# A change to a kernel

A Trainium2 kernel in raw Bass. Each change is traced through the code before it is run; then its result is given, and at the end why.

## The inputs

The reference program's inputs, by name, type and shape:

~~~text
L0_attn_x: float32 [4, 512, 128]
L0_attn_norm_w: float32 [128]
L0_attn_norm_b: float32 [128]
L0_attn_in_proj_w: float32 [772, 128]
L0_attn_conv_w: float32 [512, 4]
L0_attn_conv_b: float32 [512]
L0_attn_dt_bias: float32 [4]
L0_attn_A_log: float32 [4]
L0_attn_D: float32 [4]
L0_attn_rms_w: float32 [256]
L0_attn_out_proj_w: float32 [128, 256]
L0_ffn_gate_w: float32 [8, 128]
L0_ffn_w1: float32 [8, 128, 128]
L0_ffn_b1: float32 [8, 128]
L0_ffn_w2: float32 [8, 128, 128]
L0_ffn_b2: float32 [8, 128]
L0_ffn_w3: float32 [8, 128, 128]
L0_ffn_b3: float32 [8, 128]
L0_ffn_sw1: float32 [256, 128]
L0_ffn_sw2: float32 [256, 128]
L0_ffn_sw3: float32 [128, 256]
L0_c: float32 [4, 128]
L0_wmod: float32 [128, 768]
L1_attn_W_q: float32 [128, 128]
L1_attn_W_k: float32 [128, 128]
L1_attn_W_v: float32 [128, 128]
L1_attn_W_o: float32 [128, 128]
L1_ffn_Wr: float32 [128, 8]
L1_ffn_W1: float32 [8, 128, 512]
L1_ffn_W2: float32 [8, 512, 128]
L1_c: float32 [4, 128]
L1_wmod: float32 [128, 768]
~~~

## The kernel

This version passes the check below. Parts that the changes do not touch are left out, as marked.

~~~python
from contextlib import ExitStack
import concourse.bass as bass
from concourse import mybir
F32 = mybir.dt.float32
BF16 = mybir.dt.bfloat16
ALU = mybir.AluOpType
ACT = mybir.ActivationFunctionType
AX_X = mybir.AxisListType.X
P = 128
B, S, D = 4, 512, 128
TPB = S // P
NT = B * TPB
NTOK = B * S
# ... lines 14 to 16 left out
E0, E1 = 8, 8
HID = 512
NH, DK = 16, 8
QG = NH // 4
PIECES = 6
KR = PIECES * DK
KM = KR + 3
HALF = 64
NBLK = NT + E1 - 1
VW = DK + 1
ATT_SCALE = float(DK) ** -0.5
DENSE = B * E0
# ... lines 29 to 35 stand in the diff
SPREADS = 4
ROW = D + 4
PACKS = {
# ... lines 39 to 50 left out
def offsets(fields):
    out, at = {}, 0
    for name, width in fields:
        out[name] = (at, at + width)
        at += width
    return out, at
def adaln_kernel(nc, x_in, mod_in, mixw_in, moe0_in, attn_in, moe1_in, const_in, bconst_in, kones_in, out):
    with ExitStack() as ctx:
# ... lines 59 to 61 left out
        def sem(name):
            if name not in sems:
                sems[name] = ctx.enter_context(nc.semaphore(name))
            return sems[name]
        ps = ctx.enter_context(nc.psum_tensor("ps", [P, 8, 512], F32))
        w = {}
        packed = {}
# ... lines 69 to 79 left out
        ident, identb = w["ident"], w["identb"]
        x = sb("x", [P, NT, D])
        rows = sb("rows", [P, NT, ROW])
        xn = rows[:, :, 0:D]
        hT = sb("hT", [P, NTOK])
        siluc = sb("siluc", [P, 8])
        modT = sb("modT", [P, 6, 2, B])
# ... lines 87 to 97 left out
        ARENA = 31328
        KAUG = ARENA - NH // 2 * S
        VA = KAUG - 2 * TPB * NH * 32
        arena = sb("arena", [P, ARENA])
        class Area:
            def __init__(self, room, size):
                self.room, self.size, self.at = room, size, 0
            def take(self, n, dt=F32):
                words = n if dt == F32 else n // 2
                v = self.room[:, self.at:self.at + words]
                self.at += words
                assert self.at <= self.size, self.at
                return v if dt == F32 else v.bitcast(dt)
        ar = Area(arena, ARENA)
# ... lines 112 to 140 left out
        ar = Area(arena, ARENA)
        off, total = offsets(PACKS["moe1"])
        packed["moe1"] = ar.take(total)
        for name, (lo, hi) in off.items():
            w[name] = packed["moe1"][:, lo:hi]
        later = ar.at
# ... lines 147 to 168 stand in the diff
        mres = ar.take(16).rearrange("p (q j) -> p q j", q=4)
        mpc = ar.take(2 * 48, BF16).rearrange("p (k q j i) -> p k q j i", k=2, q=4, j=4)
        mT = ar.take(2 * S, BF16).rearrange("p (k t) -> p k t", k=2)
        used = Area(packed["mod"], offsets(PACKS["mod"])[1])
        ot = used.take(S)
        rden = ar.take(16).rearrange("p (q j) -> p q j", q=4)
# ... lines 175 to 180 stand in the diff
        xb = ar.take(NBLK * ROW).rearrange("p (j d) -> p j d", d=ROW)
        xT = ar.take(2 * P).rearrange("p (k s) -> p k s", k=2)
        gs = ar.take(2 * HID).rearrange("p (k h) -> p k h", k=2)
        w1 = ar.take(2 * HID).rearrange("p (k h) -> p k h", k=2)
# ... lines 185 to 202 left out
        RING = 3
# ... lines 204 to 213 left out
        ring = []
        units, at_slot, maxima_done = [], [], [0]
# ... lines 216 to 222 left out
            return [bj for bj, at_it in ROPE_AT.items() if at_it == it and i == (1 if bj[1] == 2 else 5)]
        def parts_at(it):
# ... lines 225 to 234 stand in the diff
                        ring.append((("mx", it + 2, n), ("mx", 16 * (it + 2) + maxima_done[n + 1])))
                if i == 2 and 0 <= it + 1 < 16:
                    ring.append((("mT", it + 1), ("mT", it + 2)))
                if i == 3 and 0 <= it - 1:
                    ring.append((("oT", it - 1), ("at", it)))
                if i == 5 and it >= 4 and it % 4 == 0:
                    ring.append((("aT", it // 4 - 1), ("aT", it // 4)))
                if i == 7 and it >= 4 and it % 4 == 0:
                    ring.append((("ao", it // 4 - 1), ("x3", it // 4)))
                for b, j in ropes_at(it, i):
# ... lines 245 to 254 stand in the diff
                if ((0, 0, 0, 1, 1, 2), (0, 1, 2, 0, 1, 0))[a][c] == i:
                    queue.dma_start(qkd[b, a, :, :, c].rearrange("r h d t -> (r h) d t"), pc[:, a, i, :])\
                        .then_inc(sem(f"parts_out{a}" if b < 2 else "parts_late"), 16)
        def relayout(queue, name, b, r):
            for a in range(2):
                if r.start == 0 and b < 2:
                    queue.wait_ge(sem(f"parts_out{a}"), 16 * PIECES * (b + 1))
                elif r.start == 0:
                    queue.wait_ge(sem("parts_late"), 2 * 16 * PIECES * (b - 1))
                aug = (qaug, kaug)[a]
                for hh in range(2):
                    queue.dma_start(aug[HALF * hh:HALF * hh + KR, b % 2, r, :],
                                    qkd[b, a, r, hh].rearrange("r c d t -> (c d) r t")).then_inc(sem(name), 16)
        @block.sync
        def _(sp):
            sp.dma_start(x[:, :, :], x_in).then_inc(sem("ld_x"), 16)
            sp.dma_start(packed["mod"][:, :], mod_in).then_inc(sem("ld_mod"), 16)
            sp.dma_start(packed["const"][:, :], const_in).then_inc(sem("ld_const"), 16)
            sp.dma_start(packed["mixw"][:, :], mixw_in).then_inc(sem("ld_mixw"), 16)
            sp.dma_start(bconst[:, :], bconst_in).then_inc(sem("ld_bconst"), 16)
            sp.dma_start(packed["moe0"][:, :], moe0_in).then_inc(sem("ld_moe0"), 16)
            sp.dma_start(packed["attn"][:, :], attn_in).then_inc(sem("ld_attn"), 16)
            sp.wait_ge(sem("pool_const"), 3)
# ... lines 278 to 284 stand in the diff
            for i in range(DENSE):
                n, e = divmod(i, E0)
                if i >= SPREADS:
                    sp.wait_ge(sem("xm"), i - SPREADS + 1)
# ... lines 289 to 304 stand in the diff
                if g == 0 and b >= 2:
                    sp.wait_ge(sem("pv"), 4 * QG * (b - 1))
                for j in range(4):
# ... lines 308 to 313 stand in the diff
                sp.dma_start(xb[:, js, :], slots[:, js, :]).then_inc(sem(f"ld_moe1_{c}"), 16)
            sp.wait_ge(sem("returned"), 16 * NBLK)
            for b in range(B):
                sp.dma_start(yt[:, TPB * b:TPB * (b + 1), :], tokens_y[1 + b * S:1 + (b + 1) * S, :]
                             .rearrange("(t p) d -> p t d", p=P)).then_inc(sem(f"ld_moe1_{b}"), 16)
            for b in (1, 0, 2, 3):
# ... lines 320 to 323 left out
                ts = slice(TPB * b, TPB * (b + 1))
                sp.dma_start(out[:, ts, :], x[:, ts, :]).then_inc(sem("stored"), 16)
            sp.wait_ge(sem("stored"), 16 * B)
        def ln_stats(v, k, src, b):
            for t in range(TPB * b, TPB * (b + 1)):
                v.bn_stats(st[:, k, t, :], src[:, t, :]).then_inc(sem("ln_stats"), 1)
        def ln_moments(v, k, b):
            v.wait_ge(sem("ln_stats"), NT * k + TPB * (b + 1))
            for t in range(TPB * b, TPB * (b + 1)):
                v.bn_aggr(mv[:, k, t, :], st[:, k, t, :]).then_inc(sem("ln_moments"), 1)
        def ln_rstd(pool, k, b):
            ts = slice(TPB * b, TPB * (b + 1))
            pool.wait_ge(sem("ln_moments"), NT * k + TPB * (b + 1))
            if k == 0:
                pool.tensor_scalar(nmean[:, ts], mv[:, k, ts, 0], -1.0, None, ALU.mult)
            pool.tensor_scalar(rs[:, k, ts], mv[:, k, ts, 1], EPS, None, ALU.add).then_inc(sem("ln_var"), 1)
            pool.wait_ge(sem("ln_var"), B * k + b + 1)
            pool.tensor_tensor(rs[:, k, ts], rs[:, k, ts], neghalf[:, ts], ALU.pow).then_inc(sem("ln_rstd"), 1)
        def ln_apply(v, k, src, dst, b):
            v.wait_ge(sem("ln_rstd"), B * k + b + 1)
            for t in range(TPB * b, TPB * (b + 1)):
                v.tensor_scalar(dst[:, t, :], src[:, t, :], mv[:, k, t, 0:1], rs[:, k, t:t + 1],
                                ALU.subtract, ALU.mult).then_inc(sem("ln_out"), 1)
        def combine(engine, b, weighted, done, n):
            ts = slice(TPB * b, TPB * (b + 1))
# ... lines 349 to 353 left out
        def _(pool):
# ... lines 355 to 365 left out
            for i in range(NT + 3):
# ... lines 367 to 375 left out
                    pool.tensor_tensor(Dx[:, k], x3, w["D"].unsqueeze(2).to_broadcast([P, HEADS, HP]),
                                       ALU.mult).then_inc(sem("Dx"), 1)
# ... lines 378 to 391 left out
                if 0 <= i - 3:
                    t = i - 3
                    pool.wait_ge(sem("o_gated"), t + 1)
# ... lines 395 to 404 stand in the diff
                else:
                    pool.wait_ge(sem("yacc"), i)
                pool.tensor_tensor(yacc[:, ts], yacc[:, ts], pr[:, i % 2, :], ALU.add).then_inc(sem("yacc"), 1)
# ... lines 408 to 413 left out
                elif i == 11:
                    pool.wait_ge(sem("ld_attn"), 16)
# ... lines 416 to 446 stand in the diff
                pool.tensor_copy(mpc[:, k, :, :, 0], mx[:, k]).then_inc(sem("m_parts"), 1)
                pool.wait_ge(sem("m_parts"), 4 * s + 1)
                pool.tensor_tensor(mres[:, :, :], mx[:, k], mpc[:, k, :, :, 0], ALU.subtract).then_inc(sem("m_parts"), 1)
                pool.wait_ge(sem("m_parts"), 4 * s + 2)
                pool.tensor_copy(mpc[:, k, :, :, 1], mres[:, :, :]).then_inc(sem("m_parts"), 1)
                pool.wait_ge(sem("m_parts"), 4 * s + 3)
                pool.tensor_tensor(mpc[:, k, :, :, 2], mres[:, :, :], mpc[:, k, :, :, 1], ALU.subtract)\
                    .then_inc(sem("m_parts"), 1)
            def router_input(b, step):
                ts = slice(TPB * b, TPB * (b + 1))
# ... lines 457 to 460 left out
                    pool.wait_ge(sem("ln_out"), NT * 3 + TPB * (b + 3))
# ... lines 462 to 469 left out
            def late_relayout(b, g):
                pool.wait_ge(sem("pv"), 4 * (QG * (b - 2) + g + 1))
# ... lines 472 to 482 stand in the diff
                    b, a = parts_at(it)
                    rest(2 * b + a)
                    parts_out(pool, b, a, 0)
# ... lines 486 to 507 left out
                pool.wait_ge(sem("pr"), DENSE + j + 1)
# ... lines 509 to 515 left out
        def _(act):
# ... lines 517 to 519 left out
                act.wait_ge(sem("ln_rstd"), b + 1)
# ... lines 521 to 534 left out
            def mixer_in(b):
                act.wait_ge(sem("xnT_ps"), b + 1)
                act.activation(hT[:, b * S:(b + 1) * S], ps[:, 6 + b % 2, :], ACT.Identity,
                               scale=w["norm_w"], bias=w["norm_b"]).then_inc(sem("hT"), 1)
            mixer_in(0)
            mixer_in(1)
            def to_tokens(b):
                for c in range(3):
# ... lines 543 to 545 left out
                    ts = slice(TPB * b, TPB * (b + 1))
# ... lines 547 to 583 left out
            def hT_evac(k, layer, scale, bias, bank=6, sequences=range(B)):
                for b in sequences:
                    act.wait_ge(sem("xnT_ps"), B * (k - 1) + b + 1)
                    act.activation(hT[:, b * S:(b + 1) * S], ps[:, bank + b % 2, :], ACT.Identity,
                                   scale=modT[:, scale, layer, b:b + 1], bias=modT[:, bias, layer, b:b + 1])\
                        .then_inc(sem("hT"), 1)
# ... lines 590 to 628 left out
                    act.wait_ge(sem("sg"), j - 1)
                act.activation(gT[:, j % 2, :], ps[:, 2 + j % 2, :], ACT.Silu).then_inc(sem("sh"), 1)
            def shared_done(n):
                act.wait_ge(sem("z_acc"), 2 * (n + 1))
                act.activation(yacc[:, n * S:(n + 1) * S], ps[:, Z_BANK[n], :], ACT.Identity).then_inc(sem("z_sb"), 1)
# ... lines 634 to 640 left out
            for j in range(3, 8):
                shared_silu(j)
# ... lines 643 to 661 stand in the diff
                    act.wait_ge(sem("parts_late"), 2 * 16 * PIECES)
                elif b >= 1:
                    act.wait_ge(sem(f"parts_out{a}"), 16 * PIECES * b)
                act.activation(pc[:, a, 0, :], qk[:, a, :], ACT.Identity).then_inc(sem("part_hi"), 1)
            def part_mid(b, a):
                act.wait_ge(sem("res"), 2 * b + a + 1)
                act.activation(pc[:, a, 1, :], qk[:, a, :], ACT.Identity).then_inc(sem("part_mid"), 1)
            def probs(u):
# ... lines 670 to 675 left out
                act.activation(pt[:, u % 4, :, 0:n], ps[:, 4 + 2 * k:6 + 2 * k, 0:n], ACT.Exp,
                               scale=ATT_SCALE).then_inc(sem("probs"), 1)
            def values(b):
                k = ring_read(act, "va", b)
                act.wait_ge(sem("va_clear"), 2 * TPB + 1)
                if b >= 2:
# ... lines 682 to 702 stand in the diff
                        s = it - 1
                        act.wait_ge(sem("pv"), 4 * (s + 1))
                        if s >= 1:
                            act.wait_ge(sem("at"), s)
                        act.activation(ot[:, :], ps[:, 3, :], ACT.Identity).then_inc(sem("ot"), 1)
# ... lines 708 to 714 left out
                    if i == 5 and it >= 4 and it % 4 == 0:
                        k = ring_read(act, "aT", it // 4 - 1)
                        act.activation(aT[:, :], ps[:, k, :], ACT.Identity).then_inc(sem("aT"), 1)
                    if parts_at(it) and i == 3:
                        part_hi(*parts_at(it))
                    if parts_at(it) and i == 5:
                        part_mid(*parts_at(it))
# ... lines 722 to 728 stand in the diff
            for j in range(NBLK):
                act.wait_ge(sem("p1_ps"), DENSE + j + 1)
                if j >= 2:
                    act.wait_ge(sem("p2_ps"), DENSE + j - 1)
                act.activation(gs[:, j % 2, :], ps[:, j % 2, :], ACT.Gelu).then_inc(sem("h1"), 1)
        @block.vector
        def _(v):
# ... lines 736 to 755 left out
            v.tensor_scalar(g, g, 2.0, None, ALU.mult).then_inc(sem("modT"), 1)
            v.tensor_scalar(modT[:, 1:5:3], modT[:, 1:5:3], 1.0, None, ALU.add).then_inc(sem("modT"), 1)
            for i in range(B + 4):
                if i < B:
                    b, ts = i, slice(TPB * i, TPB * (i + 1))
                    if b < 2:
                        v.wait_ge(sem("ln_out"), TPB * (b + 1))
# ... lines 763 to 767 left out
                if 0 <= i - 1 < B:
                    b, ts = i - 1, slice(TPB * (i - 1), TPB * i)
# ... lines 770 to 928 left out
                v.wait_ge(sem("sh"), j + 1)
# ... lines 930 to 933 left out
                    .then_inc(sem("sg"), 1)
# ... lines 935 to 979 left out
                    v.wait_ge(sem("p3_ps"), i - 1)
# ... lines 981 to 983 left out
                    .then_inc(sem("xm"), 1)
            def mask(i):
                e = i % E0
                v.wait_ge(sem("p3_ps"), i + 1)
                v.wait_ge(sem("hot"), i + 1)
                v.scalar_tensor_tensor(out=s3[:, i % 2, :], in0=ps[:, 4 + i % 2, :], scalar=w["b3"][:, e:e + 1],
                                       in1=s3[:, i % 2, :], op0=ALU.add, op1=ALU.mult).then_inc(sem("s3"), 1)
            def product(i):
                e = i % E0
                v.wait_ge(sem("p2_ps"), i + 1)
                v.wait_ge(sem("s3"), i + 1)
                if i >= 2:
# ... lines 996 to 1001 stand in the diff
                    weigh(i + 1)
                if i < 32:
# ... lines 1004 to 1041 stand in the diff
                    v.wait_ge(sem("x3"), b + 1)
                    ln_stats(v, 4, x, b)
                elif step == 1:
# ... lines 1045 to 1047 left out
                elif step == 3:
                    v.wait_ge(sem("ln_out"), NT * 3 + TPB * (b + 3))
# ... lines 1050 to 1052 left out
                else:
                    v.wait_ge(sem("h4_scaled"), b + 1)
# ... lines 1055 to 1075 stand in the diff
                o4 = ps[:, k, :].rearrange("p (q j d) -> p q j d", q=4, j=4)
                if s >= 1:
                    v.wait_ge(sem("at"), s)
# ... lines 1079 to 1082 left out
                v.tensor_tensor(at[:, :, 4 * g:4 * g + 4, :], o4[:, :, :, 0:DK],
                                rden[:, :, :].unsqueeze(3).to_broadcast([P, 4, 4, DK]), ALU.mult).then_inc(sem("at"), 1)
            def attn_out(b):
                k = ring_read(v, "ao", b)
# ... lines 1087 to 1098 stand in the diff
                    if i == 3 and 0 <= it - 1:
                        o_norm(it - 1)
# ... lines 1101 to 1153 left out
                        v.wait_ge(sem("p1_ps"), DENSE + j - 1)
# ... lines 1155 to 1160 left out
                    v.wait_ge(sem("p2_ps"), DENSE + j + 1)
                    v.tensor_copy(ys[:, j, :], ps[:, 6 + j % 2, 0:D]).then_inc(sem("pr"), 1)
# ... lines 1163 to 1170 left out
        def _(pe):
# ... lines 1172 to 1179 left out
            pe.wait_ge(sem("modT"), 2)
# ... lines 1181 to 1192 left out
            def transposes(k, b, bank=6):
                pe.wait_ge(sem("ln_out"), NT * (k - 1) + TPB * (b + 3))
                if b >= 2:
                    pe.wait_ge(sem("hT"), B * (k - 1) + b - 1)
                for i in range(TPB):
                    mm = pe.transpose(ps[:, bank + b % 2, i * P:(i + 1) * P], xn[:, TPB * b + i, :], ident)
                mm.then_inc(sem("xnT_ps"), 1)
# ... lines 1200 to 1215 left out
                pe.wait_ge(sem("hT"), b + 1)
# ... lines 1217 to 1240 left out
                    pe.wait_ge(sem("hT"), B)
# ... lines 1242 to 1328 left out
                        pe.wait_ge(sem("hT"), B * (k - 1) + b)
# ... lines 1330 to 1333 left out
            def shared_in(j, bank):
                n, i = divmod(j, 2)
                ts = slice(n * S, (n + 1) * S)
                pe.wait_ge(sem("hT"), B + n + 1)
                if j >= 2:
                    pe.wait_ge(sem("sh"), j - 1)
                    pe.wait_ge(sem("sg"), j - 1)
# ... lines 1341 to 1346 left out
                pe.wait_ge(sem("sg"), j + 1)
                if n >= 2 and i == 0:
                    pe.wait_ge(sem("z_sb"), n - 1)
# ... lines 1350 to 1357 left out
                pe.wait_ge(sem("hT"), B + b + 1)
# ... lines 1359 to 1378 left out
            def expert_out(i):
                e = i % E0
                pe.wait_ge(sem("h1"), i + 1)
                if i >= 2:
# ... lines 1383 to 1431 stand in the diff
                    t = TPB * b + i
                    mm = pe.matmul(ps[:, k, i * P:(i + 1) * P], hT[:, t * P:(t + 1) * P], w["wv"], start=True,
                                   stop=True)
                mm.then_inc(sem("ring_ps"), 1)
            def scores(s, i):
                b, g = divmod(s, QG)
                if b >= 2 and i == 0:
                    pe.wait_ge(sem("aug_group"), 64 * (QG * (b - 2) + g + 1))
                elif g == 0 and i == 0:
                    pe.wait_ge(sem(f"aug_first{b}"), 128)
                elif b == 0 and g == 1 and i == 0:
                    pe.wait_ge(sem("aug0"), 64)
                k = ring_bank("mx", s, i)
                col = 0
                for qt, j in units[i]:
                    n = P * (qt + 1)
                    lo = HALF * (j % 2)
                    mm = pe.matmul(ps[:, k, col:col + n],
                                   qaug[lo:lo + KR, b % 2, 2 * g + j // 2, qt * P:(qt + 1) * P],
# ... lines 1451 to 1456 stand in the diff
                for qt in range(4):
                    mm = pe.transpose(ps[0:12, k, 64 * qt:64 * (qt + 1)].bitcast(BF16),
                                      mpc[:, s % 2, qt].rearrange("p j i -> p (j i)"), identb)
                mm.then_inc(sem("ring_ps"), 1)
            def scores_T(u):
# ... lines 1462 to 1469 left out
                for qh in range(2):
                    for hh in range(2):
                        bank, lo = 4 + 2 * (u % 2) + hh, HALF * hh
# ... lines 1473 to 1475 left out
                for hh in range(2):
                    bank, lo = 4 + 2 * (u % 2) + hh, HALF * hh
# ... lines 1478 to 1499 left out
                mm.then_inc(sem("ring_ps"), 1)
            def a_T(b):
                pe.wait_ge(sem("at"), 4 * (b + 1))
# ... lines 1503 to 1505 left out
                mm.then_inc(sem("ring_ps"), 1)
            def attn_out(b):
                pe.wait_ge(sem("aT"), b + 1)
                pe.wait_ge(sem("wog"), 1)
                k = ring_bank("ao", b)
                for qt in range(4):
# ... lines 1512 to 1526 stand in the diff
                            scores(it + 2, u)
                    if 0 <= it < 16:
# ... lines 1529 to 1538 left out
                        attn_out(it // 4 - 1)
                    for b, j in ropes_at(it, i):
# ... lines 1541 to 1548 stand in the diff
            pe.matmul(ps[:, 7, 0:NT * E1], w["tri"], hot, start=True, stop=True)
            pe.matmul(ps[:, 7, NT * E1:2 * NT * E1], ones[:, :], hot, start=True, stop=True).then_inc(sem("rank_ps"), 1)
# ... lines 1551 to 1565 left out
                    pe.wait_ge(sem("w1"), j + 1)
                    if j >= 2:
                        pe.wait_ge(sem("h1"), DENSE + j - 1)
# ... lines 1569 to 1571 left out
                    mm.then_inc(sem("p1_ps"), 1)
                if 0 <= i - 1 < NBLK:
                    j = i - 1
                    pe.wait_ge(sem("h1"), DENSE + j + 1)
                    if j >= 2:
                        pe.wait_ge(sem("pr"), DENSE + j - 1)
# ... lines 1578 to 1582 left out
                    mm.then_inc(sem("p2_ps"), 1)
def shape_constants():
# ... lines 1585 to 1590 left out
    cos = np.cos(ang)[:, d // 2].T
    sin = np.sin(ang)[:, d // 2].T * np.where(d % 2 == 0, -1.0, 1.0)[:, None]
    mask = np.zeros((P, 4 * P), np.float32)
# ... lines 1594 to 1666 left out
~~~

## The check

Each version is built for the chip and then run in the instruction-level simulator with its race detector on. The run must end, and the outputs must be finite and agree with the reference within bounds. A version can fail by a data race, a semaphore race, a deadlock, NaN or inf, wrong values, a read of memory that it has not written, or a refusal by the build. The simulator fills memory that was never written with NaN and refuses most reads of bytes that still belong to an earlier tile.

## Change 1, to the kernel above

~~~diff
--- before.py
+++ after.py
@@ -29,7 +29,6 @@
 NEG = -1e30
 MOD1_BANK = (5, 6, 7, 1)
 Z_BANK = (6, 0, 6, 0)
-Y0T_BANK = (0, 1, 6, 7)
 ROUTE0, ROUTE1 = 17, 22
 CHOSEN = 2.0 ** -120
 SHARED_AT = (4, 9, 14)
@@ -147,22 +146,18 @@
         rt = ar.take(12 * NT * 8).rearrange("p (i t e) -> p i t e", i=12, e=8)
         wT = sb("wT", [P, P])
         by_expert = rt[:, 6].rearrange("p t e -> p (t e)")
-        wb = ar.take(SPREADS * S).rearrange("p (k t) -> p k t", k=SPREADS)
-        xm = ar.take(2 * S).rearrange("p (k t) -> p k t", k=2)
-        gT = ar.take(4 * S).rearrange("p (k t) -> p k t", k=4)
-        s3 = ar.take(2 * S).rearrange("p (k t) -> p k t", k=2)
-        pr = ar.take(2 * S).rearrange("p (k t) -> p k t", k=2)
-        yacc = ar.take(NTOK)
-        assert ar.at <= VA
+        low = Area(arena, later)
+        yacc = low.take(NTOK)
+        xm = low.take(2 * S).rearrange("p (k t) -> p k t", k=2)
+        gT = low.take(2 * S).rearrange("p (k t) -> p k t", k=2)
+        wb = low.take(SPREADS * S).rearrange("p (k t) -> p k t", k=SPREADS)
+        s3 = low.take(2 * S).rearrange("p (k t) -> p k t", k=2)
+        pr = low.take(2 * S).rearrange("p (k t) -> p k t", k=2)
         wtop = sb("wtop", [P, NT])
         ar.at = later
         qaug = ar.take(2 * 8 * S, BF16).rearrange("p (k a t) -> p k a t", k=2, a=8)
         kaug = arena[:, KAUG:ARENA].bitcast(BF16).rearrange("p (k a t) -> p k a t", k=2, a=NH // 2)
         va = arena[:, VA:KAUG].rearrange("p (k t h d) -> p k t h d", k=2, t=TPB, h=NH)
-        used = Area(packed["moe0"], offsets(PACKS["moe0"])[1])
-        ropet = used.take(4 * S).rearrange("p (k t) -> p k t", k=4)
-        qk = used.take(2 * S).rearrange("p (k t) -> p k t", k=2)
-        junk = used.take(2 * S, BF16).rearrange("p (k t) -> p k t", k=2)
         pc = ar.take(6 * S, BF16).rearrange("p (a i t) -> p a i t", a=2, i=3)
         pt = ar.take(4 * 2 * S).rearrange("p (k a t) -> p k a t", k=4, a=2)
         mx = ar.take(2 * 16).rearrange("p (k q j) -> p k q j", k=2, q=4)
@@ -175,6 +170,9 @@
         at = ar.take(TPB * D).rearrange("p (q h d) -> p q h d", q=TPB, h=NH)
         aT = used.take(S)
         wog = used.take(B * D).rearrange("p (b d) -> p b d", b=B)
+        ropet = ar.take(4 * S).rearrange("p (k t) -> p k t", k=4)
+        qk = ar.take(2 * S).rearrange("p (k t) -> p k t", k=2)
+        junk = ar.take(2 * S, BF16).rearrange("p (k t) -> p k t", k=2)
         assert ar.at <= VA
         ar.at = later
         ar.take(12 * NT * 8)
@@ -225,10 +223,20 @@
             return {3: (2, 0), 4: (2, 1), 7: (3, 0), 8: (3, 1)}.get(it + 1)
         def ring_projection(b, j):
             ring.append(((("rope", b, j), ("rope", 4 * b + j + 1)) if j < 4 else (("va", b), ("va", b + 1))))
-        for b in (0, 1):
-            for j in range(5):
-                ring_projection(b, j)
-        for it in range(-2, 17):
+        for r in range(E0, DENSE):
+            n, k = r // E0 - 1, r % E0
+            if k == 2:
+                ring.append((("y0T", n), ("x2", n + 1)))
+            if k == 4:
+                ring.append((("x3T", n), ("hT", 2 * B + n + 1)))
+            if n < 2:
+                for j in {5: (0, 1), 6: (2, 3), 7: (4,)}.get(k, ()):
+                    ring_projection(n, j)
+            if r >= DENSE - 8:
+                for u in at_slot[r - DENSE + 8]:
+                    ring.append((("mx", 0, u), ("mx", maxima_done[u + 1])))
+        RING_MAIN = len(ring)
+        for it in range(-1, 17):
             for i in range(8):
                 if it + 2 < 16:
                     for n in at_slot[i]:
@@ -245,10 +253,21 @@
                     ring_projection(b, j)
                 if it in (4, 8) and i == 6:
                     ring_projection((it + 4) // 4, 4)
+                if (it, i) == (0, 1):
+                    ring.append((("y0T", B - 1), ("x2", B)))
+                if (it, i) == (3, 1):
+                    ring.append((("x3T", B - 1), ("hT", 3 * B)))
         ring_at = {item: n for n, (item, _) in enumerate(ring)}
+        def bank_of(n):
+            return n % 2 if n < RING_MAIN else (n - RING_MAIN) % RING
+        def ring_free(pe, bank, n):
+            earlier = [m for m in range(n) if bank_of(m) == bank]
+            if earlier:
+                reader, count = ring[earlier[-1]][1]
+                pe.wait_ge(sem(reader), count)
         def ring_read(engine, *item):
             engine.wait_ge(sem("ring_ps"), ring_at[item] + 1)
-            return ring_at[item] % RING
+            return bank_of(ring_at[item])
         def parts_out(queue, b, a, i):
             queue.wait_ge(sem(("part_hi", "part_mid", "parts")[i]), 2 * b + a + 1)
             for c in range(PIECES):
@@ -278,7 +297,10 @@
             sp.dma_start(slots_x.rearrange("(j p) d -> p j d", p=P), zeros[:, :].unsqueeze(1)
                          .to_broadcast([P, NBLK, ROW])).then_inc(sem("slots_clear"), 16)
             sp.wait_ge(sem("x1"), NT)
-            sp.dma_start(packed["moe1"][:, :], moe1_in).then_inc(sem("ld_moe1"), 16)
+            for k in range(2):
+                for hh in range(2):
+                    sp.dma_start(kaug[HALF * hh + KR:HALF * hh + KM, k, :, :], kones_in)\
+                        .then_inc(sem("aug_first0"), 16)
             sp.wait_ge(sem("wT"), 1)
             sp.dma_start(wd.rearrange("e (t p) -> (e t) p", p=P), wT[:, :]).then_inc(sem("weights_out"), 16)
             sp.wait_ge(sem("weights_out"), 16)
@@ -289,16 +311,13 @@
                     sp.wait_ge(sem("hot"), i - SPREADS + 1)
                 sp.dma_start(wb[:, i % SPREADS, :], wd[e:e + 1, n * S:(n + 1) * S].to_broadcast([P, S]))\
                     .then_inc(sem(f"spread{i % SPREADS}"), 16)
-            for k in range(2):
-                for hh in range(2):
-                    sp.dma_start(kaug[HALF * hh + KR:HALF * hh + KM, k, :, :], kones_in)\
-                        .then_inc(sem("aug_first0"), 16)
-            for b in range(2):
-                for i in range(3):
-                    parts_out(sp, b, 0, i)
-                    parts_out(sp, b, 1, i)
-                relayout(sp, f"aug_first{b}", b, slice(0, 2))
-                relayout(sp, ("aug0", "aug_first1")[b], b, slice(2, 8))
+                if i in (22, DENSE - 1):
+                    b = int(i > 22)
+                    for part in range(3):
+                        parts_out(sp, b, 0, part)
+                        parts_out(sp, b, 1, part)
+                    relayout(sp, f"aug_first{b}", b, slice(0, 2))
+                    relayout(sp, ("aug0", "aug_first1")[b], b, slice(2, 8))
             for s in range(NT):
                 sp.wait_ge(sem("mT"), s + 1)
                 b, g = divmod(s, QG)
@@ -308,6 +327,11 @@
                     lo = HALF * (j % 2) + KR
                     sp.dma_start(qaug[lo:lo + 3, b % 2, 2 * g + j // 2, :], mT[3 * j:3 * j + 3, s % 2, :])\
                         .then_inc(sem(f"m_rows{s % 2}"), 16)
+                if s in (2, 4, 6, 8):
+                    if s == 2:
+                        sp.wait_ge(sem("x2"), B)
+                    cs = slice((s // 2 - 1) * later // 4, s // 2 * later // 4)
+                    sp.dma_start(packed["moe1"][:, cs], moe1_in[:, cs]).then_inc(sem("ld_moe1"), 16)
             sp.wait_ge(sem("scattered"), 16 * NT)
             slots = slots_x.rearrange("(j p) d -> p j d", p=P)
             for c, js in enumerate(BLOCK_GROUPS):
@@ -395,10 +419,35 @@
                     pool.tensor_tensor(x[:, t, :], x[:, t, :], o[:, t % 2, :], ALU.add).then_inc(sem("x1"), 1)
                 if i >= 9 and i % TPB == 1:
                     ln_rstd(pool, 2, i // TPB - 2)
+            def rotate(i):
+                a = i % 2
+                pool.wait_ge(sem("rope"), 2 * (i + 1))
+                if i >= 2:
+                    pool.wait_ge(sem("parts"), i - 1)
+                pool.tensor_tensor(qk[:, a, :], ropet[:, 2 * a, :], ropet[:, 2 * a + 1, :], ALU.add)\
+                    .then_inc(sem("qk"), 1)
+            def rest(i):
+                a = i % 2
+                pool.wait_ge(sem("part_hi"), i + 1)
+                pool.tensor_tensor(qk[:, a, :], qk[:, a, :], pc[:, a, 0, :], ALU.subtract).then_inc(sem("res"), 1)
+            def last_part(i):
+                a = i % 2
+                pool.wait_ge(sem("part_mid"), i + 1)
+                pool.tensor_tensor(pc[:, a, 2, :], qk[:, a, :], pc[:, a, 1, :], ALU.subtract).then_inc(sem("parts"), 1)
             ln_rstd(pool, 2, B - 1)
             for i in range(32):
                 n, e = divmod(i, E0)
                 ts = slice(n * S, (n + 1) * S)
+                if n >= 1 and e == 2:
+                    ln_rstd(pool, 3, n - 1)
+                if 1 <= n < 3 and e in (5, 6):
+                    rotate(2 * (n - 1) + e - 5)
+                if 1 <= n < 3 and e == 7:
+                    rest(2 * (n - 1))
+                if n >= 2 and e == 0:
+                    rest(2 * (n - 2) + 1)
+                if n >= 2 and e in (1, 2):
+                    last_part(2 * (n - 2) + e - 1)
                 pool.wait_ge(sem("pr"), i + 1)
                 if e == 0:
                     pool.wait_ge(sem("z_sb"), n + 1)
@@ -416,31 +465,6 @@
                     pool.wait_ge(sem("mod0"), 2 * B)
                     pool.tensor_tensor(wog[:, :, :], mod1[:, :, 0:D], w["wo"].unsqueeze(1).to_broadcast([P, B, D]),
                                        ALU.mult).then_inc(sem("wog"), 1)
-            def rotate(i):
-                a = i % 2
-                pool.wait_ge(sem("rope"), 2 * (i + 1))
-                if i >= 2:
-                    pool.wait_ge(sem("parts"), i - 1)
-                pool.tensor_tensor(qk[:, a, :], ropet[:, 2 * a, :], ropet[:, 2 * a + 1, :], ALU.add)\
-                    .then_inc(sem("qk"), 1)
-            def rest(i):
-                a = i % 2
-                pool.wait_ge(sem("part_hi"), i + 1)
-                pool.tensor_tensor(qk[:, a, :], qk[:, a, :], pc[:, a, 0, :], ALU.subtract).then_inc(sem("res"), 1)
-            def last_part(i):
-                a = i % 2
-                pool.wait_ge(sem("part_mid"), i + 1)
-                pool.tensor_tensor(pc[:, a, 2, :], qk[:, a, :], pc[:, a, 1, :], ALU.subtract).then_inc(sem("parts"), 1)
-            ln_rstd(pool, 3, 0)
-            ln_rstd(pool, 3, 1)
-            rotate(0)
-            rotate(1)
-            rest(0)
-            rest(1)
-            last_part(0)
-            last_part(1)
-            ln_rstd(pool, 3, 2)
-            ln_rstd(pool, 3, 3)
             def max_parts(s):
                 k = s % 2
                 pool.wait_ge(sem("mx"), 16 * (s + 1))
@@ -472,11 +496,10 @@
                 if b > 2 or g > 0:
                     pool.wait_ge(sem("aug_group"), 64 * (QG * (b - 2) + g))
                 relayout(pool, "aug_group", b, slice(2 * g, 2 * g + 2))
-            for stage in (rotate, rest, last_part):
-                stage(2)
-                stage(3)
             for it in range(-1, 15):
                 max_parts(it + 1)
+                if it == 0:
+                    ln_rstd(pool, 3, B - 1)
                 if it in (4, 5, 8, 9):
                     late_relayout(2 if it < 8 else 3, 2 * (it % 4))
                 if parts_at(it):
@@ -643,19 +666,6 @@
                 if j % 2 == 1:
                     shared_done(j // 2 - 1)
             shared_done(B - 1)
-            for i in range(32):
-                n, e = divmod(i, E0)
-                act.wait_ge(sem(f"spread{i % SPREADS}"), 16 * (i // SPREADS + 1))
-                if i >= 2:
-                    act.wait_ge(sem("pr"), i - 1)
-                act.activation(s3[:, i % 2, :], wb[:, i % SPREADS, :], ACT.Sign).then_inc(sem("hot"), 1)
-                act.wait_ge(sem("p1_ps"), i + 1)
-                if i >= 2:
-                    act.wait_ge(sem("p2_ps"), i - 1)
-                elif i == 0:
-                    act.wait_ge(sem("sg"), 8)
-                act.activation(gT[:, i % 2, :], ps[:, 2 + i % 2, :], ACT.Silu, bias=w["b1"][:, e:e + 1])\
-                    .then_inc(sem("h1"), 1)
             def part_hi(b, a):
                 act.wait_ge(sem("qk"), 2 * b + a + 1)
                 if b == 3:
@@ -682,21 +692,43 @@
                     act.wait_ge(sem("pv"), 4 * QG * (b - 1))
                 act.activation(va[:, b % 2, :, :, 0:DK], ps[:, k, :].rearrange("p (t h d) -> p t h d", t=TPB, h=NH),
                                ACT.Identity).then_inc(sem("va"), 1)
-            hT_evac(3, 1, 1, 0, bank=4, sequences=range(0, 1))
-            part_hi(0, 0)
-            part_hi(0, 1)
-            part_mid(0, 0)
-            part_mid(0, 1)
-            hT_evac(3, 1, 1, 0, bank=4, sequences=range(1, 2))
-            values(0)
-            for a in range(2):
-                part_hi(1, a)
-            for a in range(2):
-                part_mid(1, a)
-            values(1)
-            hT_evac(3, 1, 1, 0, bank=4, sequences=range(2, B))
-            for it in range(-2, 17):
+            def gated(n):
+                ts = slice(n * S, (n + 1) * S)
+                act.wait_ge(sem("yacc"), 8 * (n + 1))
+                act.activation(yacc[:, ts], yacc[:, ts], ACT.Identity, scale=modT[:, 5, 0, n:n + 1])\
+                    .then_inc(sem("y0"), 1)
+            def x3_T(n):
+                k = ring_read(act, "x3T", n)
+                act.activation(hT[:, n * S:(n + 1) * S], ps[:, k, :], ACT.Identity, scale=modT[:, 1, 1, n:n + 1],
+                               bias=modT[:, 0, 1, n:n + 1]).then_inc(sem("hT"), 1)
+            for i in range(32):
+                n, e = divmod(i, E0)
+                act.wait_ge(sem(f"spread{i % SPREADS}"), 16 * (i // SPREADS + 1))
+                if i >= 2:
+                    act.wait_ge(sem("pr"), i - 1)
+                act.activation(s3[:, i % 2, :], wb[:, i % SPREADS, :], ACT.Sign).then_inc(sem("hot"), 1)
+                act.wait_ge(sem("p1_ps"), i + 1)
+                if i >= 2:
+                    act.wait_ge(sem("p2_ps"), i - 1)
+                elif i == 0:
+                    act.wait_ge(sem("sg"), 8)
+                act.activation(gT[:, i % 2, :], ps[:, 2 + i % 2, :], ACT.Silu, bias=w["b1"][:, e:e + 1])\
+                    .then_inc(sem("h1"), 1)
+                if n >= 1:
+                    if e == 1:
+                        gated(n - 1)
+                    if e == 4:
+                        x3_T(n - 1)
+                if 1 <= n < 3 and e == 7:
+                    values(n - 1)
+                    part_hi(n - 1, 0)
+                if n >= 2 and e in (0, 1, 2):
+                    (part_hi, part_mid, part_mid)[e](n - 2, (1, 0, 1)[e])
+            gated(B - 1)
+            for it in range(-1, 17):
                 for i in range(8):
+                    if (it, i) == (3, 2):
+                        x3_T(B - 1)
                     if 0 <= it < 16:
                         probs(8 * it + i)
                     if i == 1 and it >= 1:
@@ -722,7 +754,7 @@
                     if it in (4, 8) and i == 6:
                         values((it + 4) // 4)
             for b in range(B):
-                act.wait_ge(sem("xnT_ps"), B * 3 + b + 1)
+                act.wait_ge(sem("xnT_ps"), B * 2 + b + 1)
                 act.activation(hT[:, b * S:(b + 1) * S], ps[:, 6 + b % 2, :], ACT.Identity).then_inc(sem("hT"), 1)
             act.wait_ge(sem("top_diff"), 1)
             act.activation(rt[:, 10, :, 0], rt[:, 9, :, 0], ACT.Exp).then_inc(sem("top_exp"), 1)
@@ -996,6 +1028,35 @@
                     v.wait_ge(sem("yacc"), i - 1)
                 v.scalar_tensor_tensor(out=pr[:, i % 2, :], in0=ps[:, 6 + i % 2, :], scalar=w["b2"][:, e:e + 1],
                                        in1=s3[:, i % 2, :], op0=ALU.add, op1=ALU.mult).then_inc(sem("pr"), 1)
+            def rope(b, j):
+                k = ring_read(v, "rope", b, j)
+                if b >= 1:
+                    v.wait_ge(sem("qk"), 2 * (b - 1) + j // 2 + 1)
+                v.tensor_tensor(ropet[:, j, :], ps[:, k, :], w[("cos", "sin")[j % 2]], ALU.mult)\
+                    .then_inc(sem("rope"), 1)
+            def residual(n):
+                tt = slice(TPB * n, TPB * (n + 1))
+                k = ring_read(v, "y0T", n)
+                v.tensor_tensor(x[:, tt, :], x[:, tt, :], ps[:, k, :].rearrange("p (t d) -> p t d", t=TPB),
+                                ALU.add).then_inc(sem("x2"), 1)
+                v.wait_ge(sem("x2"), n + 1)
+                ln_stats(v, 3, x, n)
+                ln_moments(v, 3, n)
+            def maximum(s, u):
+                k = ring_read(v, "mx", s, u)
+                if u == 0 and s >= 2:
+                    v.wait_ge(sem("m_parts"), 4 * (s - 1))
+                col = 0
+                for c, (qt, j) in enumerate(units[u]):
+                    n = P * (qt + 1)
+                    done = 16 * s + maxima_done[u] + c
+                    if done >= 2:
+                        v.wait_ge(sem("mx"), done - 1)
+                    v.tensor_tensor_reduce(out=junk[:, done % 2, 0:n], in0=ps[:, k, col:col + n],
+                                           in1=w["mask"][:, (3 - qt) * P:4 * P], scale=1.0, scalar=3 * NEG,
+                                           op0=ALU.add, op1=ALU.max, accum_out=mx[:, s % 2, qt, j:j + 1])\
+                        .then_inc(sem("mx"), 1)
+                    col += n
             weigh(0)
             for i in range(33):
                 if i + 1 < 32:
@@ -1004,38 +1065,19 @@
                     mask(i)
                 if i >= 1:
                     product(i - 1)
+                n, e = i // E0 - 1, i % E0
+                if 0 <= n < 3:
+                    if e == 2:
+                        residual(n)
+                    if e == 3:
+                        ln_apply(v, 3, x, xn, n)
+                if 0 <= n < 2 and e in (5, 6):
+                    rope(n, 2 * (e - 5))
+                    rope(n, 2 * (e - 5) + 1)
+                if 24 <= i < 32:
+                    for u in at_slot[i - 24]:
+                        maximum(0, u)
             v.wait_ge(sem("p3_ps"), 32)
-            def rope(b, j):
-                k = ring_read(v, "rope", b, j)
-                if b >= 1:
-                    v.wait_ge(sem("qk"), 2 * (b - 1) + j // 2 + 1)
-                v.tensor_tensor(ropet[:, j, :], ps[:, k, :], w[("cos", "sin")[j % 2]], ALU.mult)\
-                    .then_inc(sem("rope"), 1)
-            def gated(n):
-                ts = slice(n * S, (n + 1) * S)
-                v.wait_ge(sem("yacc"), 8 * (n + 1))
-                v.tensor_scalar(yacc[:, ts], yacc[:, ts], modT[:, 5, 0, n:n + 1], None, ALU.mult)\
-                    .then_inc(sem("y0"), 1)
-            def residual(n):
-                tt = slice(TPB * n, TPB * (n + 1))
-                v.wait_ge(sem("y0T_ps"), n + 1)
-                v.tensor_tensor(x[:, tt, :], x[:, tt, :], ps[:, Y0T_BANK[n], :].rearrange("p (t d) -> p t d", t=TPB),
-                                ALU.add).then_inc(sem("x2"), 1)
-                v.wait_ge(sem("x2"), n + 1)
-                ln_stats(v, 3, x, n)
-                ln_moments(v, 3, n)
-            gated(0)
-            gated(1)
-            residual(0)
-            residual(1)
-            ln_apply(v, 3, x, xn, 0)
-            for i in range(4):
-                rope(0, i)
-            gated(2)
-            gated(3)
-            residual(2)
-            residual(3)
-            ln_apply(v, 3, x, xn, 1)
             def router_input(b, step):
                 ts = slice(TPB * b, TPB * (b + 1))
                 if step == 0:
@@ -1055,21 +1097,6 @@
                     v.tensor_tensor(xn[:, ts, :], xn[:, ts, :],
                                     mod1[:, b, D:2 * D].unsqueeze(1).to_broadcast([P, TPB, D]), ALU.add)\
                         .then_inc(sem("h4"), 1)
-            def maximum(s, u):
-                k = ring_read(v, "mx", s, u)
-                if u == 0 and s >= 2:
-                    v.wait_ge(sem("m_parts"), 4 * (s - 1))
-                col = 0
-                for c, (qt, j) in enumerate(units[u]):
-                    n = P * (qt + 1)
-                    done = 16 * s + maxima_done[u] + c
-                    if done >= 2:
-                        v.wait_ge(sem("mx"), done - 1)
-                    v.tensor_tensor_reduce(out=junk[:, done % 2, 0:n], in0=ps[:, k, col:col + n],
-                                           in1=w["mask"][:, (3 - qt) * P:4 * P], scale=1.0, scalar=3 * NEG,
-                                           op0=ALU.add, op1=ALU.max, accum_out=mx[:, s % 2, qt, j:j + 1])\
-                        .then_inc(sem("mx"), 1)
-                    col += n
             def o_norm(s):
                 b, g = divmod(s, QG)
                 k = ring_read(v, "oT", s)
@@ -1087,12 +1114,12 @@
                 tt = slice(TPB * b, TPB * (b + 1))
                 v.tensor_tensor(x[:, tt, :], x[:, tt, :], ps[:, k, :].rearrange("p (t d) -> p t d", t=TPB), ALU.add)\
                     .then_inc(sem("x3"), 1)
-            for j in range(4):
-                rope(1, j)
-            ln_apply(v, 3, x, xn, 2)
-            ln_apply(v, 3, x, xn, 3)
-            for it in range(-2, 17):
+            for it in range(-1, 17):
                 for i in range(8):
+                    if (it, i) == (0, 3):
+                        residual(B - 1)
+                    if (it, i) == (2, 7):
+                        ln_apply(v, 3, x, xn, B - 1)
                     if it + 2 < 16:
                         for u in at_slot[i]:
                             maximum(it + 2, u)
@@ -1383,49 +1410,15 @@
                     pe.wait_ge(sem("pr"), i - 1)
                 pe.matmul(ps[:, 6 + i % 2, :], w["w2"][:, e * D:(e + 1) * D], gT[:, i % 2, :], start=True,
                           stop=True).then_inc(sem("p2_ps"), 1)
-            pe.wait_ge(sem("sh"), 8)
-            pe.wait_ge(sem("z_sb"), B)
-            for i in range(32):
-                e = i % E0
-                pe.wait_ge(sem("xm"), i + 1)
-                if i >= 2:
-                    pe.wait_ge(sem("h1"), i - 1)
-                    pe.wait_ge(sem("s3"), i - 1)
-                pe.matmul(ps[:, 2 + i % 2, :], w["w1"][:, e * D:(e + 1) * D], xm[:, i % 2, :], start=True,
-                          stop=True).then_inc(sem("p1_ps"), 1)
-                pe.matmul(ps[:, 4 + i % 2, :], w["w3"][:, e * D:(e + 1) * D], xm[:, i % 2, :], start=True,
-                          stop=True).then_inc(sem("p3_ps"), 1)
-                if i >= 1:
-                    expert_out(i - 1)
-            expert_out(31)
-            pe.wait_ge(sem("h1"), 32)
-            pe.wait_ge(sem("s3"), 32)
             def ring_bank(*item):
                 n = ring_at[item]
-                if n >= RING:
-                    reader, count = ring[n - RING][1]
-                    pe.wait_ge(sem(reader), count)
-                return n % RING
+                ring_free(pe, bank_of(n), n)
+                return bank_of(n)
             def project(b, j):
                 k = ring_bank("rope", b, j)
                 pe.wait_ge(sem("hT"), 2 * B + b + 1)
                 pe.matmul(ps[:, k, :], w[("wq", "wqs", "wk", "wks")[j]], hT[:, b * S:(b + 1) * S], start=True,
                           stop=True).then_inc(sem("ring_ps"), 1)
-            def y0_T(n):
-                pe.wait_ge(sem("y0"), n + 1)
-                for i in range(TPB):
-                    mm = pe.transpose(ps[:, Y0T_BANK[n], i * P:(i + 1) * P],
-                                      yacc[:, n * S + i * P:n * S + (i + 1) * P], ident)
-                mm.then_inc(sem("y0T_ps"), 1)
-            y0_T(0)
-            y0_T(1)
-            transposes(3, 0, bank=4)
-            pe.wait_ge(sem("ld_attn"), 16)
-            for i in range(4):
-                project(0, i)
-            y0_T(2)
-            y0_T(3)
-            transposes(3, 1, bank=4)
             def project_values(b):
                 k = ring_bank("va", b)
                 for i in range(TPB):
@@ -1451,6 +1444,50 @@
                                    kaug[lo:lo + KR, b % 2, 2 * g + j // 2, 0:n], start=True, stop=True)
                     col += n
                 mm.then_inc(sem("ring_ps"), 1)
+            def y0_T(n):
+                k = ring_bank("y0T", n)
+                pe.wait_ge(sem("y0"), n + 1)
+                for i in range(TPB):
+                    mm = pe.transpose(ps[:, k, i * P:(i + 1) * P], yacc[:, n * S + i * P:n * S + (i + 1) * P], ident)
+                mm.then_inc(sem("ring_ps"), 1)
+            def x3_T(n):
+                k = ring_bank("x3T", n)
+                pe.wait_ge(sem("ln_out"), NT * 2 + TPB * (n + 3))
+                for i in range(TPB):
+                    mm = pe.transpose(ps[:, k, i * P:(i + 1) * P], xn[:, TPB * n + i, :], ident)
+                mm.then_inc(sem("ring_ps"), 1)
+            pe.wait_ge(sem("sh"), 8)
+            pe.wait_ge(sem("z_sb"), B)
+            for i in range(32):
+                e = i % E0
+                pe.wait_ge(sem("xm"), i + 1)
+                if i >= 2:
+                    pe.wait_ge(sem("h1"), i - 1)
+                    pe.wait_ge(sem("s3"), i - 1)
+                pe.matmul(ps[:, 2 + i % 2, :], w["w1"][:, e * D:(e + 1) * D], xm[:, i % 2, :], start=True,
+                          stop=True).then_inc(sem("p1_ps"), 1)
+                pe.matmul(ps[:, 4 + i % 2, :], w["w3"][:, e * D:(e + 1) * D], xm[:, i % 2, :], start=True,
+                          stop=True).then_inc(sem("p3_ps"), 1)
+                if i >= 1:
+                    expert_out(i - 1)
+                n, e = i // E0 - 1, i % E0
+                if n >= 0:
+                    if e == 2:
+                        y0_T(n)
+                    if e == 4:
+                        x3_T(n)
+                if 0 <= n < 2:
+                    if e in (5, 6):
+                        project(n, 2 * (e - 5))
+                        project(n, 2 * (e - 5) + 1)
+                    if e == 7:
+                        project_values(n)
+                if i >= 24:
+                    for u in at_slot[i - 24]:
+                        scores(0, u)
+            expert_out(31)
+            pe.wait_ge(sem("h1"), 32)
+            pe.wait_ge(sem("s3"), 32)
             def maxima_T(s):
                 pe.wait_ge(sem("m_parts"), 4 * (s + 1))
                 k = ring_bank("mT", s)
@@ -1512,15 +1549,9 @@
                     mm = pe.matmul(ps[:, k, qt * P:(qt + 1) * P], aT[:, qt * P:(qt + 1) * P], wog[:, b, :], start=True,
                                    stop=True)
                 mm.then_inc(sem("ring_ps"), 1)
-            for b in range(2):
-                for j in range(4):
-                    if b > 0:
-                        project(b, j)
-                project_values(b)
-            for it in range(-2, 17):
-                if it == -1:
-                    transposes(3, 2, bank=4)
-                    transposes(3, 3, bank=4)
+            for it in range(-1, 17):
+                if it == 0:
+                    pe.wait_ge(sem("pr"), DENSE)
                 for i in range(8):
                     if it + 2 < 16:
                         for u in at_slot[i]:
@@ -1541,8 +1572,12 @@
                         project(b, j)
                     if it in (4, 8) and i == 6:
                         project_values((it + 4) // 4)
+                    if (it, i) == (0, 1):
+                        y0_T(B - 1)
+                    if (it, i) == (3, 1):
+                        x3_T(B - 1)
             pe.wait_ge(sem("probs"), 128)
-            pe.wait_ge(sem("ld_moe1"), 16)
+            pe.wait_ge(sem("ld_moe1"), 64)
             router(4, w["wr"], "gate1_ps")
             pe.wait_ge(sem("route"), ROUTE1)
             hot = rt[:, 5].rearrange("p t e -> p e t")
~~~

### Trace

1. Hunks in order.
   - Y0T_BANK goes. `yacc, xm, gT, wb, s3, pr` move to `low` inside [0, later), and gT shrinks from 4 to 2 slots. `ropet, qk, junk` move from packed moe0 to the arena.
   - The ring starts with entries for r = 8..31 on banks 0/1, then uses three banks after RING_MAIN.
   - SP: kones come earlier, parts_out/relayout run at i = 22 and 31, and moe1 loads in four chunks.
   - Pool: rotate/rest/last_part and ln_rstd(3) enter the expert loop.
   - ACT: gated, x3_T, values and part_* enter the expert loop. xnT_ps is counted from B*2.
   - DVE: residual, ln_apply, rope and maximum(0) enter the loop.
   - PE: y0_T, x3_T, project and scores(0) enter the loop, the ring replaces fixed banks, and ld_moe1 is awaited at 64. The old block between experts and attention is removed.

2. Space. Does it fit?
   - low takes 2048+1024+1024+2048+1024+1024 = 8192 words and must be ≤ later. The PACKS lines are left out, so later cannot be formed exactly.
   - Above later: qaug 4096, pc 1536, pt 4096, mx 32, mres 16, mpc 48, mT 512, rden 16, at 512, ropet 2048, qk 1024, junk 512 = 14448.
   - VA = 31328-4096-4096 = 23136, so later ≤ 8688 is needed. Expert weights of 8*512 + 8*4*128 = 8192 plus a router are consistent with both limits.
   - gT is indexed `i % 2` or `j % 2` in every printed line; the shared product's lines are left out.

3. Ring order, PE against list.
   - At i = 10: y0_T(0), index 0, bank 0. At 12: x3_T(0), index 1, bank 1. At 13: rope 0,1, indices 2,3. At 14: rope 2,3. At 15: va. At 24..31: `scores(0, u)` last. The list appends in the same order.
   - Index 2 reuses bank 0 and waits x2 ≥ 1. Index 3 waits hT ≥ 9, which ACT's x3_T(0) increments as 2B+1.
   - Bank 2 enters only after the loop, behind `pe.wait_ge(sem("h1"), 32)`. Banks 6/7 are covered by `pr` ≥ DENSE at it == 0, banks 4/5 by s3 ≥ 32.

4. Does the interleaving deadlock?
   - ACT at i = 9 runs gated(0), needing yacc 8. PE at 10 transposes. DVE at 10 runs residual(0) after product(9). Pool at 10 runs ln_rstd(3,0). DVE at 11 runs ln_apply, making ln_out 44 = NT*2+12. PE at 12 runs x3_T and ACT at 12 evacuates.
   - DVE at 11 runs product(10), needing yacc 9, which Pool has already given. No cycle appears.
   - SP at i = 22 needs part_mid 2 and parts 2: ACT gives part_mid at 17 and 18, Pool last_part at 17 and 18. ACT's part_hi(1,0) at 23 needs parts_out0 ≥ 96, from the six DMAs of SP's step 22.
   - SP at 31 needs parts 4, which Pool gives at 26. These close.

5. Semaphore counts.
   - aug_first0: kones 4*16 plus relayout 4*16 = 128, as scores(0,0) waits. aug_first1: 64+64.
   - ld_moe1: four chunks, 64, and PE waits the full count.
   - xnT_ps no longer receives layer 3's four increments, so B*2+b+1 fits the last loop.

6. Does the moe1 load overwrite live low buffers? It starts after x2 ≥ 4. residual(3) follows y0_T(3), which follows gated(3) with yacc 32, so pr is read. DVE waited p3_ps 32 (xm), and product(31) waited p2_ps 32 (gT). mask waited hot 32 (wb). Closed.

7. hT reuse: x3_T(0) overwrites hT columns 0..511, which weigh(0..7) read. DVE incremented ln_out after those reads. Closed by `ln_out` ≥ 44.

8. Waits lost with the removed PE block.
   - Old PE: `y0_T(0)`, `y0_T(1)`, `transposes(3, 0, bank=4)`, `pe.wait_ge(sem("ld_attn"), 16)`, then `project(0, i)`. The first three have replacements. The ld_attn wait has none: no added line names ld_attn.
   - project now waits only its ring bank and `hT`, then reads `w["wq"]` or its siblings, the attention projection weights that this wait preceded. SP fills `packed["attn"]` by DMA with `.then_inc(sem("ld_attn"), 16)`.

9. Does another chain bring ld_attn to PE before i = 13?
   - The printed waiter is Pool: `elif i == 11: pool.wait_ge(sem("ld_attn"), 16)`, placed after yacc's twelfth increment. Of yacc's increments, only 13 and later come after this wait.
   - PE at i = 13 has xm 14 (DVE weigh(13), in trip 12), h1 13, and pr 11 from expert_out(12). product(10) needed yacc 9. DVE's trip 12 includes at most product(11), needing yacc 10.
   - hT 9 comes from ACT trip 12: pr 11, ring_ps 2, ln_out 44, and ln_rstd from Pool's trip 10, before its trip 11. x2 ≥ 1 comes from DVE trip 10. None reaches yacc 13.
   - Projections 2 and 3 at i = 14 get pr 12, hence yacc 10: also short.

10. Could SP's queue order help? attn_in is issued before the spreads, and those are awaited. The Trainium skill's DMA page says completion is not FIFO per issuing engine and that only the full count shows all data landed. The early issue makes stale bytes unlikely, yet nothing orders the write with the read. A hidden earlier PE wait cannot be excluded, but the explicit old wait just before the first projection speaks against it.

11. Remaining places. kones moves up to just after x1 ≥ NT; the last mixer readers of that region are left out. va_clear's position is left out. x3_T(3) at (3,1) follows ln_apply at (2,7), and project(3, j) waits hT 12. Those printed orders hold.

12. Weighing. Deadlock, counts and ring banks close. The one open edge is `packed["attn"]`: the DMA write against the PE read in project(0, 0), unordered on every schedule by the printed lines. A race detector should report it at i = 13, before any value could be wrong. The forecast is a data race, with the left-out PE lines as the remaining doubt.

Verdict before the run: it fails with a data race (chance of passing: 23 in 100).

### Result

The version passed the check. It also gave the right result on a Trainium2 chip.

## Why change 1 passed

A near version deadlocked:

~~~text
DeadlockException: Deadlock detected!
simulate(): machine quiescent with 34 timeline(s) still parked — deadlock:
  core 0 I-1050: parked on SemWait { wait: SyncWait { sync_type: semaphore, id: 173, ant_name: Some("posu"), wait_mode: sem_ge_imm, wait_value: Some(1), wait_reg: None }, receive_overhead_ns: 8 }
  core 0 I-2388: parked on SemWait { wait: SyncWait { sync_type: semaphore, id: 183, ant_name: Some("xnT_ps"), wait_mode: sem_ge_imm, wait_value: Some(13), wait_reg: None }, receive_overhead_ns: 8 }
[cut]
~~~

From that version to this one:

~~~diff
--- before.py
+++ after.py
@@ -755,5 +755,5 @@
                         values((it + 4) // 4)
             for b in range(B):
-                act.wait_ge(sem("xnT_ps"), B * 3 + b + 1)
+                act.wait_ge(sem("xnT_ps"), B * 2 + b + 1)
                 act.activation(hT[:, b * S:(b + 1) * S], ps[:, 6 + b % 2, :], ACT.Identity).then_inc(sem("hT"), 1)
             act.wait_ge(sem("top_diff"), 1)
~~~

The change moves layer 3's transposes out of `transposes(3, ...)`, which ended in `.then_inc(sem("xnT_ps"), 1)`, into `x3_T`, which ends in `.then_inc(sem("ring_ps"), 1)`. ACT's matching `hT_evac(3, ...)`, which awaited `xnT_ps` 9 to 12, becomes `x3_T` with `ring_read(act, "x3T", n)`. Four increments therefore leave `xnT_ps`: the final evacuation used to follow counts 13 to 16 and must now follow 9 to 12. `act.wait_ge(sem("xnT_ps"), B * 2 + b + 1)` does that.

The near version kept `B * 3 + b + 1`. Its message shows I-2388 parked on `xnT_ps` with `wait_value: Some(13)`, a value nothing reaches any more, because the total is now 12. The other printed wait, on `posu`, is likely downstream, since routing needs the evacuated `hT`.

The deciding rule comes from the code: an absolute wait must cover the increments it relies on, with a value that is still reachable. The message confirms it. `hT` needs no such shift, because `x3_T` on ACT still increments it once per sequence. `ln_out` also keeps its counts: PE's `x3_T` waits `NT * 2 + TPB * (n + 3)`, 44 to 56, as `transposes(3, b)` did.

The trace in hindsight. Steps 10 and 12 went wrong. Step 10 said that nothing orders the load of `packed["attn"]` with the read in `project(0, 0)`, and step 12 forecast a data race from that. Steps 8 and 9 hold for the printed lines: no added line names `ld_attn`, and the counts are xm 14, pr 11, yacc 10. Those lines do not establish that no order exists, nor that `w["wq"]` lies in `packed["attn"]`. The clean run under the race detector says the accesses are ordered or do not conflict. Which of the two is not settled here. Step 10 also admitted that a hidden earlier wait was possible, yet step 12 let the suspicion outweigh it.

Step 5 did reach the real danger point. It recounted `xnT_ps` and accepted `B*2+b+1`, which matches the message about 13. It gave that one line and did not name it as the riskiest edit. In step 2 the expert weight size was a guess, not a count.

To carry over. When a stage that incremented a shared semaphore is moved to another one, recount every later absolute wait on the old semaphore and check that its final value is still reachable. A deleted wait is a question about remaining order, not yet a race.
